# A change to a kernel

A Trainium2 kernel in Tile for eight cores. Each change is traced through the code before it is run; then its result is given, and at the end why.

## The inputs

From the reference program:

~~~python
kernel_name = 'mk_xattn_ffn_d1_seqx_r4_89651b'
~~~

The reference program's inputs, by name, type and shape, before any split over the cores:

~~~text
x: bfloat16 [4, 512, 256]
ctx_1024: bfloat16 [4, 512, 256]
L0_xattn_Wq: bfloat16 [256, 256]
L0_xattn_bq: bfloat16 [256]
L0_xattn_Wk: bfloat16 [256, 256]
L0_xattn_bk: bfloat16 [256]
L0_xattn_Wv: bfloat16 [256, 256]
L0_xattn_bv: bfloat16 [256]
L0_xattn_Wo: bfloat16 [256, 256]
L0_xattn_bo: bfloat16 [256]
L0_ffn_gate_w: bfloat16 [8, 256]
L0_ffn_gate_b: bfloat16 [8]
L0_ffn_w0: bfloat16 [8, 512, 256]
L0_ffn_b0: bfloat16 [8, 512]
L0_ffn_w1: bfloat16 [8, 512, 256]
L0_ffn_b1: bfloat16 [8, 512]
L0_ffn_w2: bfloat16 [8, 256, 512]
L0_ffn_b2: bfloat16 [8, 256]
~~~

## The kernel

This version passes the check below.

~~~python
import numpy as np
from concourse import bass, mybir
BF = mybir.dt.bfloat16
F16 = mybir.dt.float16
F32 = mybir.dt.float32
ALU = mybir.AluOpType
ACT = mybir.ActivationFunctionType
AX = mybir.AxisListType
GROUP = [list(range(8))]
def input_shard_spec():
    cores = ("core_a", "core_b", "hbm")
    batch = ("core_a", "core_b")
    return {
        "x": (batch, None, None),
        "ctx_1024": (batch, None, None),
        "L0_ffn_w0": (cores, None, None),
        "L0_ffn_w1": (cores, None, None),
        "L0_ffn_w2": (cores, None, None),
    }
def _tables():
    t = np.arange(256)
    blocks = []
    for f in (np.arange(2, 257, 2), np.arange(1, 256, 2)):
        ang = 2 * np.pi * (np.outer(t, f) % 512) / 512
        sin = np.sin(ang)
        sin[:, f == 256] = 0.0
        blocks.append((np.cos(ang), sin, np.where(f == 256, 0.5, 1.0)))
    fwd = np.stack([np.concatenate([c, s], axis=1) for c, s, _ in blocks], axis=1) / 16.0
    fwd = fwd.reshape(2, 128, 2, 256).transpose(1, 0, 2, 3)
    inv = np.stack([(m * w).T / 16.0 for i in range(2) for m, w in ((b[i], b[2]) for b in blocks)], axis=0)
    inv = inv.transpose(1, 0, 2)
    heads = (np.arange(128)[:, None] // 16 == np.arange(8)[None, :]).astype(np.float64)
    heads = np.stack([heads, -heads], axis=1)
    sgn = np.zeros((2, 128, 6, 16))
    for half in range(2):
        for blk, v in enumerate((1, 1 - 2 * half, 1, 1 - 2 * half, -1, 2 * half - 1)):
            sgn[half, :, blk] = 16.0 * v
    first = np.concatenate([fwd.reshape(128, 1024), np.eye(128), heads.reshape(128, 16)], axis=1)
    c = lambda a: np.ascontiguousarray(a).astype(np.float16)
    return c(first), c(inv), c(sgn)
def kernel(tc, ins, outs):
    nc = tc.nc
    first_np, inv_np, sgn_np = _tables()
    first_d = nc.inline_tensor(first_np, name="dft_fwd")
    inv_d = nc.inline_tensor(inv_np, name="dft_inv")
    sgn_d = nc.inline_tensor(sgn_np, name="half_sign")
    ET = mybir.EngineType
    with tc.sbuf_pool(name="sb", bufs=1) as sb, tc.sbuf_pool(name="wk", bufs=3) as wk, tc.psum_pool(
        name="ps", bufs=6
    ) as ps, tc.psum_pool(name="po", bufs=2) as po, tc.manual_schedule(
        engines={ET.PE, ET.Activation, ET.DVE, ET.SP}
    ):
        def bank(shape, dt, name):
            return ps.tile(shape, dt, name=name, tag="b")
        def copy(eng, dst, src):
            if eng is nc.scalar:
                nc.scalar.copy(dst, src)
            else:
                eng.tensor_copy(dst, src)
        x = sb.tile([128, 4, 256], BF, name="x")
        ctx = sb.tile([128, 4, 256], BF, name="ctx")
        first = sb.tile([128, 1168], F16, name="first")
        fwd = first[:, 0:1024].rearrange("p (a e c) -> p a e c", a=2, e=2)
        id16 = first[:, 1024:1152]
        heads = first[:, 1152:1168].rearrange("p (s h) -> p s h", s=2)
        inv = sb.tile([128, 4, 256], F16, name="inv")
        sgn = sb.tile([128, 6, 16], F16, name="sgn")
        xo = sb.tile([128, 2, 256], BF, name="xo")
        id32 = sb.tile([128, 128], F32, name="id32")
        idneg = sb.tile([16, 16], F16, name="idneg")
        idbf = sb.tile([128, 128], BF, name="idbf")
        wq, wk_, wv, wo = (sb.tile([128, 2, 256], BF, name="nat" + n) for n in "qkvo")
        wnat = [wq, wk_, wv, wo]
        rows = sb.tile([80, 128], BF, name="rows")
        bv = sb.tile([1, 256], BF, name="bv")
        bo = sb.tile([1, 256], BF, name="bo")
        b2 = sb.tile([8, 256], BF, name="b2")
        gbb = sb.tile([128, 8], BF, name="gbb")
        w0n = sb.tile([128, 4, 256], BF, name="w0n")
        w1n = sb.tile([128, 4, 256], BF, name="w1n")
        w2n = sb.tile([128, 2, 512], BF, name="w2n")
        def rows128(ap):
            return ap.rearrange("(a p) d -> p a d", p=128)
        nc.sync.dma_start(out=x[:], in_=rows128(ins["x"][0]))
        nc.scalar.dma_start(out=ctx[:], in_=rows128(ins["ctx_1024"][0]))
        nc.sync.dma_start(out=first[:], in_=first_d[:, :])
        for i, n in ((1, "Wk"), (0, "Wq")):
            nc.sync.dma_start(out=wnat[i][:], in_=rows128(ins["L0_xattn_" + n]))
        nc.sync.dma_start(out=w0n[:], in_=rows128(ins["L0_ffn_w0"][0]))
        nc.sync.dma_start(out=w1n[:], in_=rows128(ins["L0_ffn_w1"][0]))
        nc.sync.dma_start(out=inv[:], in_=inv_d[:, :, :])
        nc.sync.dma_start(out=wv[:], in_=rows128(ins["L0_xattn_Wv"]))
        nc.sync.dma_start(out=w2n[:], in_=rows128(ins["L0_ffn_w2"][0]))
        nc.sync.dma_start(out=rows[0:32], in_=ins["L0_ffn_b0"].rearrange("e (k p) -> (e k) p", p=128))
        nc.sync.dma_start(out=rows[32:64], in_=ins["L0_ffn_b1"].rearrange("e (k p) -> (e k) p", p=128))
        nc.sync.dma_start(out=rows[64:80], in_=ins["L0_ffn_gate_w"].rearrange("e (k p) -> (e k) p", p=128))
        nc.sync.dma_start(out=bv[:], in_=ins["L0_xattn_bv"][None, :])
        half = nc.sync.partition_id() & 1
        nc.sync.dma_start(out=sgn[:], in_=sgn_d[bass.ds(half, 1)].rearrange("o p b h -> (o p) b h"))
        nc.sync.dma_start(out=wo[:], in_=rows128(ins["L0_xattn_Wo"]))
        nc.sync.dma_start(out=xo[:], in_=rows128(ins["x"][0, bass.ds(half * 256, 256), :]))
        nc.sync.dma_start(out=bo[:], in_=ins["L0_xattn_bo"][None, :])
        nc.sync.dma_start(out=b2[:], in_=ins["L0_ffn_b2"][:, :])
        nc.sync.dma_start(out=gbb[:], in_=ins["L0_ffn_gate_b"][None, :].broadcast_to([128, 8]))
        warm = sb.tile([128, 256], F16, name="warm")
        nc.vector.memset(warm[:], 0.0)
        eps = sb.tile([128, 1], F32, name="eps")
        nc.vector.memset(eps[:], 1e-5)
        one = sb.tile([128, 1], F16, name="one")
        nc.vector.memset(one[:], 1.0)
        row1 = sb.tile([16, 128], F32, name="row1")
        nc.vector.memset(row1[:], 1.0)
        row1b = sb.tile([1, 128], BF, name="row1b")
        nc.vector.memset(row1b[:], 1.0)
        mhalf = sb.tile([128, 2], F32, name="mhalf")
        nc.gpsimd.memset(mhalf[:], -0.5)
        two = sb.tile([128, 2, 8], F32, name="two")
        nc.gpsimd.memset(two[:], 3.0e38)
        tiny = sb.tile([128, 4], F32, name="tiny")
        nc.scalar.activation(tiny[:, 0:1], eps[:], ACT.Sqrt)
        def fill(n):
            p = bank([128, 256], F32, "fill")
            for _ in range(n):
                nc.tensor.matmul(p[:], warm[:, 0:128], warm[:], start=True, stop=True)
        fill(26)
        st = sb.tile([128, 4, 6], F32, name="st")
        mv = sb.tile([128, 4, 2], F32, name="mv")
        sd = sb.tile([128, 4], F32, name="sd")
        rs = sb.tile([128, 4], F32, name="rs")
        nmr = sb.tile([128, 4], F32, name="nmr")
        ceo = sb.tile([128, 2, 2, 256], F16, name="ceo")
        xeo = sb.tile([128, 2, 2, 256], F16, name="xeo")
        xn = sb.tile([128, 4, 256], F16, name="xn")
        nc.gpsimd.tensor_copy(idbf[:], id16)
        nc.gpsimd.tensor_tensor(ceo[:, 1], ctx[:, 0:2], ctx[:, 2:4], ALU.subtract)
        nc.gpsimd.tensor_copy(id32[:], id16)
        nc.gpsimd.tensor_scalar(idneg[:], id16[0:16, 0:16], -1.0, None, ALU.mult)
        for a in range(4):
            nc.vector.bn_stats(st[:, a], x[:, a])
        nc.vector.tensor_tensor(ceo[:, 0], ctx[:, 0:2], ctx[:, 2:4], ALU.add)
        for a in range(4):
            nc.vector.bn_aggr(mv[:, a], st[:, a])
        nc.scalar.activation(sd[:], mv[:, :, 1], ACT.Sqrt, bias=eps[:])
        nc.vector.reciprocal(rs[:], sd[:])
        nc.vector.scalar_tensor_tensor(nmr[:], mv[:, :, 0], -1.0, rs[:], ALU.mult, ALU.mult)
        for a in (2, 3):
            nc.scalar.activation(xn[:, a], x[:, a], ACT.Identity, bias=nmr[:, a : a + 1], scale=rs[:, a : a + 1])
        for a in (0, 1):
            nc.vector.tensor_scalar(xn[:, a], x[:, a], mv[:, a, 0:1], rs[:, a : a + 1], ALU.subtract, ALU.mult)
        nc.vector.tensor_tensor(xeo[:, 0], xn[:, 0:2], xn[:, 2:4], ALU.add)
        nc.vector.tensor_tensor(xeo[:, 1], xn[:, 0:2], xn[:, 2:4], ALU.subtract)
        wT = [sb.tile([128, 2, 256], F16, name="wT%d" % i) for i in range(4)]
        wop = sb.tile([128, 2, 256], BF, name="wop")
        def transpose_w(i, eng):
            pt = bank([128, 2, 2, 128], BF, "pt")
            for a in range(2):
                for b in range(2):
                    src = wop[:, a] if i == 3 else wnat[i][:, a]
                    nc.tensor.transpose(pt[:, b, a], src[:, b * 128 : (b + 1) * 128], idbf[:])
            src, dst = pt[:].rearrange("p b a c -> p b (a c)"), wT[i][:]
            if i == 2:
                src, dst = src.rearrange("p b (h d) -> p b h d", d=16), dst.rearrange("p b (d h) -> p b h d", h=16)
            copy(eng, dst, src)
        xh = sb.tile([128, 2, 2, 2, 128], F16, name="xh")
        ch = sb.tile([128, 2, 2, 2, 128], F16, name="ch")
        def forward(src, dst, engs):
            for k in range(2):
                p = bank([128, 2, 256], F32, "pf")
                for eo in range(2):
                    for a in range(2):
                        nc.tensor.matmul(
                            p[:, eo],
                            src[:, eo, a, k * 128 : (k + 1) * 128],
                            fwd[:, a, eo],
                            start=(a == 0),
                            stop=(a == 1),
                        )
                copy(
                    engs[k],
                    dst[:, k].rearrange("p c e f -> p e c f"),
                    p[:].rearrange("p e (c f) -> p e c f", c=2),
                )
        q = sb.tile([128, 2, 512], F16, name="q")
        kk = sb.tile([128, 2, 512], F16, name="kk")
        v = sb.tile([128, 4, 256], F16, name="v")
        def project(i, src, dst, engs):
            for c in range(2):
                p = bank([128, 512], F32, "pq")
                for k in range(2):
                    nc.tensor.matmul(
                        p[:],
                        wT[i][:, k, c * 128 : (c + 1) * 128],
                        src[:, k].rearrange("p c e f -> p (c e f)"),
                        start=(k == 0),
                        stop=(k == 1),
                    )
                copy(engs[c], dst[:, c], p[:])
        mine = sb.tile([128, 2048], BF, name="mine")
        mine2 = sb.tile([128, 1024], BF, name="mine2")
        every = sb.tile([128, 8, 2048], BF, name="every")
        every2 = sb.tile([128, 8, 1024], BF, name="every2")
        m0 = mine[:, 0:1024].rearrange("p (k h) -> p k h", k=2)
        m1 = mine[:, 1024:2048].rearrange("p (k h) -> p k h", k=2)
        m2 = mine2[:].rearrange("p (k d) -> p k d", k=4)
        def transpose_e(src, dst, na, nb, engs):
            for b in range(nb):
                pt = bank([128, na, 128], BF, "pt")
                for a in range(na):
                    nc.tensor.transpose(pt[:, a], src[:, a, b * 128 : (b + 1) * 128], idbf[:])
                copy(engs[b], dst[:, b, :], pt[:].rearrange("p a c -> p (a c)"))
        forward(ceo, ch, (nc.scalar, nc.scalar))
        transpose_w(1, nc.scalar)
        transpose_w(0, nc.vector)
        forward(xeo, xh, (nc.vector, nc.scalar))
        project(1, ch, kk, (nc.scalar, nc.scalar))
        transpose_e(w0n, m0, 4, 2, (nc.vector, nc.scalar))
        project(0, xh, q, (nc.vector, nc.scalar))
        transpose_e(w1n, m1, 4, 2, (nc.scalar, nc.scalar))
        transpose_w(2, nc.scalar)
        fill(3)
        nc.scalar.activation(tiny[:, 1:2], sd[:, 0:1], ACT.Exp)
        z1 = sb.tile([128, 2, 512], F16, name="z1")
        z2 = sb.tile([128, 2, 512], F16, name="z2")
        pr = bank([128, 4, 16], F32, "pr")
        for c in range(2):
            nc.vector.tensor_mul(z1[:, c], q[:, c], kk[:, c])
            nc.vector.tensor_mul(z2[:, c, 0:256], q[:, c, 0:256], kk[:, c, 256:512])
            nc.vector.tensor_mul(z2[:, c, 256:512], q[:, c, 256:512], kk[:, c, 0:256])
        for c in range(2):
            hs = slice(c * 8, c * 8 + 8)
            for eo in range(2):
                co = slice(eo * 128, eo * 128 + 128)
                si = slice(256 + eo * 128, 256 + eo * 128 + 128)
                nc.tensor.matmul(pr[:, eo, hs], z1[:, c, co], heads[:, 0], start=True, stop=False)
                nc.tensor.matmul(pr[:, eo, hs], z1[:, c, si], heads[:, 0], start=False, stop=True)
                nc.tensor.matmul(pr[:, 2 + eo, hs], z2[:, c, co], heads[:, 1], start=True, stop=False)
                nc.tensor.matmul(pr[:, 2 + eo, hs], z2[:, c, si], heads[:, 0], start=False, stop=True)
        r = sb.tile([128, 4, 16], F16, name="r")
        rneg = sb.tile([128, 2, 16], F16, name="rneg")
        nc.vector.tensor_copy(r[:], pr[:])
        nc.vector.tensor_scalar(rneg[:], pr[:].rearrange("p (c e) h -> p e c h", e=2)[:, 1], -1.0, None, ALU.mult)
        pcs = [bank([16, 256], F32, "pc") for hf in range(2)]
        for hf in range(2):
            for k in range(4):
                lhs = rneg[:, k // 2] if (hf == 1 and k % 2 == 1) else r[:, k]
                nc.tensor.matmul(pcs[hf][:], lhs, inv[:, k, :], start=(k == 0), stop=(k == 3))
        m16 = sb.tile([16, 16], F32, name="m16")
        m8 = sb.tile([16, 8], F32, name="m8")
        for hf in range(2):
            nc.vector.max(m16[:, 8 * hf : 8 * hf + 8], pcs[hf][:])
        nc.vector.max(m8[:], m16[:])
        nm = sb.tile([16, 1], F32, name="nm")
        nc.vector.tensor_scalar(nm[:], m8[:, 0:1], -1.0, None, ALU.mult)
        ex = sb.tile([16, 512], F32, name="ex")
        for hf in range(2):
            nc.scalar.activation(ex[:, hf * 256 : hf * 256 + 256], pcs[hf][:], ACT.Exp, bias=nm[:])
        for g in range(2):
            p = bank([128, 2, 256], F32, "pv")
            for f in range(2):
                for k in range(2):
                    nc.tensor.matmul(p[:, f], ch[:, k, g, f], wT[2][:, k, :], start=(k == 0), stop=(k == 1))
            nc.scalar.copy(v[:, 2 * g : 2 * g + 2], p[:])
        pm = bank([128, 2], F32, "pm")
        for k in range(2):
            for a in range(2):
                nc.tensor.matmul(
                    pm[:, k : k + 1],
                    ceo[:, 0, a, k * 128 : (k + 1) * 128],
                    one[:],
                    start=(a == 0),
                    stop=(a == 1),
                )
        mctx = sb.tile([128, 2], F16, name="mctx")
        nc.scalar.mul(mctx[:], pm[:], 1.0 / 512)
        nc.gpsimd.tensor_copy(
            wop[:].rearrange("p a (d h) -> p a d h", h=16), wo[:].rearrange("p a (h d) -> p a d h", d=16)
        )
        bvp = sb.tile([1, 256], BF, name="bvp")
        nc.gpsimd.tensor_copy(bvp[:].rearrange("p (d h) -> p d h", h=16), bv[:].rearrange("p (h d) -> p d h", d=16))
        s = sb.tile([16, 512], F16, name="s")
        ssum = sb.tile([16, 2], F32, name="ssum")
        for hf in range(2):
            hs = slice(hf * 256, hf * 256 + 256)
            nc.vector.scalar_tensor_tensor(
                s[:, hs], pcs[hf][:], m8[:, 2:3], ex[:, hs], ALU.is_ge, ALU.mult, accum_out=ssum[:, hf : hf + 1]
            )
        dg = sb.tile([16, 2, 16], F32, name="dg")
        for hf in range(2):
            nc.vector.tensor_scalar(dg[:, hf], id32[0:16, 0:16], ssum[:, hf : hf + 1], None, ALU.mult)
        fill(9)
        pst = bank([128, 2, 2, 16], F32, "pst")
        for eo in range(2):
            for a in range(2):
                nc.tensor.matmul(
                    pst[:, eo, a], s[:, a * 128 : (a + 1) * 128], id16[0:16, 0:16], start=True, stop=False
                )
                nc.tensor.matmul(
                    pst[:, eo, a],
                    s[:, 256 + a * 128 : 384 + a * 128],
                    idneg[:] if eo else id16[0:16, 0:16],
                    start=False,
                    stop=True,
                )
        psum = bank([128, 16], F32, "psum")
        for hf in range(2):
            nc.tensor.matmul(psum[:], row1[:], dg[:, hf], start=(hf == 0), stop=(hf == 1))
        sT = sb.tile([128, 2, 2, 16], F16, name="sT")
        nc.vector.tensor_copy(sT[:], pst[:])
        rsum = sb.tile([128, 16], F32, name="rsum")
        nc.vector.reciprocal(rsum[:], psum[:])
        sgr = sb.tile([128, 6, 16], F32, name="sgr")
        nc.vector.tensor_mul(sgr[:], sgn[:], rsum[:, None, :].broadcast_to([128, 6, 16]))
        psf = bank([128, 4, 16], F32, "psf")
        for cs in range(2):
            for eo in range(2):
                for a in range(2):
                    nc.tensor.matmul(
                        psf[:, 2 * cs + eo],
                        fwd[:, a, eo, cs * 128 : (cs + 1) * 128],
                        sT[:, eo, a],
                        start=(a == 0),
                        stop=(a == 1),
                    )
        sf = sb.tile([128, 6, 16], F16, name="sf")
        nc.vector.tensor_mul(sf[:, 0:4], psf[:], sgr[:, 0:4])
        nc.vector.tensor_mul(sf[:, 4:6], psf[:, 2:4], sgr[:, 4:6])
        pm = bank([128, 2], F32, "pm")
        for c in range(2):
            nc.tensor.matmul(pm[:, c : c + 1], bvp[:, c * 128 : (c + 1) * 128], one[0:1, :], start=True, stop=False)
            for k in range(2):
                nc.tensor.matmul(
                    pm[:, c : c + 1],
                    wT[2][:, k, c * 128 : (c + 1) * 128],
                    mctx[:, k : k + 1],
                    start=False,
                    stop=(k == 1),
                )
        vb = sb.tile([128, 2], F32, name="vb")
        nc.scalar.copy(vb[:], pm[:])
        transpose_w(3, nc.scalar)
        transpose_e(w2n, m2, 2, 4, (nc.scalar,) * 4)
        with tc.collective(replica_groups=GROUP, shared_outs=[every[:], every2[:]], sems=2) as cc:
            ra, rb = cc.sems
            inc = cc.remote_dma_broadcast_einops(every[:], mine[:], remote_sem=ra, repeat="R p f -> S p R f")
            inc2 = cc.remote_dma_broadcast_einops(every2[:], mine2[:], remote_sem=rb, repeat="R p f -> S p R f")
            cc.wait_inc(ra, inc, acquire=[every[:]])
            cc.wait_inc(rb, inc2, acquire=[every2[:]])
        cols = sb.tile([128, 64], F32, name="cols")
        gw = sb.tile([128, 2, 8], BF, name="gw")
        pt = bank([128, 80], BF, "pt")
        nc.tensor.transpose(pt[:], rows[:], idbf[0:80, 0:80])
        nc.scalar.copy(cols[:], pt[:, 0:64])
        nc.scalar.copy(gw[:], pt[:, 64:80].rearrange("p (e k) -> p k e", k=2))
        nc.scalar.activation(tiny[0:16, 2:3], ex[:, 0:1], ACT.Silu)
        pws = [po.tile([128, 256], F32, name="pw", tag="o") for a in range(2)]
        for a in range(2):
            nc.tensor.matmul(pws[a][:], idbf[:], xo[:, a], start=True, stop=False)
            nc.tensor.matmul(pws[a][:], row1b[:], bo[:], start=False, stop=False)
        y = sb.tile([128, 4, 256], F16, name="y")
        t = sb.tile([128, 4, 256], F16, name="t")
        def dh(ap):
            return ap.rearrange("p e (d h) -> p e d h", h=16)
        def spread(ap):
            return ap[:, :, None, :].broadcast_to([128, 2, 16, 16])
        sr, si, sn = spread(sf[:, 0:2]), spread(sf[:, 2:4]), spread(sf[:, 4:6])
        vr, vi = dh(v[:, 0:2]), dh(v[:, 2:4])
        at = sb.tile([128, 2, 256], F16, name="at")
        pas = [bank([128, 256], F32, "pa") for c in range(2)]
        parts = ((y[:, 0:2], vr, sr, 0), (t[:, 0:2], vi, sn, 0), (y[:, 2:4], vi, sr, 2), (t[:, 2:4], vr, si, 2))
        for i, (dst, vv, ss, k0) in enumerate(parts):
            nc.vector.tensor_mul(dh(dst), vv, ss)
            if i == 2:
                fill(1)
            for c in range(2):
                for k in range(2):
                    nc.tensor.matmul(
                        pas[c][:],
                        dst[:, k, c * 128 : (c + 1) * 128],
                        inv[:, k0 + k, :],
                        start=(i == 0 and k == 0),
                        stop=(i == 3 and k == 1),
                    )
        nc.scalar.activation(at[:, 0], pas[0][:], ACT.Identity, bias=vb[:, 0:1])
        nc.vector.tensor_scalar(at[:, 1], pas[1][:], vb[:, 1:2], None, ALU.add)
        xm = sb.tile([128, 2, 256], F32, name="xm")
        st2 = sb.tile([128, 2, 6], F32, name="st2")
        mv2 = sb.tile([128, 2, 2], F32, name="mv2")
        ve2 = sb.tile([128, 2], F32, name="ve2")
        rs2 = sb.tile([128, 2], F32, name="rs2")
        xn2 = sb.tile([128, 2, 256], F32, name="xn2")
        xtb = sb.tile([128, 2, 256], BF, name="xtb")
        xlo = sb.tile([128, 2, 256], BF, name="xlo")
        fill(4)
        for a in range(2):
            for c in range(2):
                nc.tensor.matmul(
                    pws[a][:], at[:, c, a * 128 : (a + 1) * 128], wT[3][:, c, :], start=False, stop=(c == 1)
                )
            nc.vector.bn_stats(st2[:, a], pws[a][:])
            nc.vector.bn_aggr(mv2[:, a], st2[:, a])
            nc.vector.tensor_scalar(ve2[:, a : a + 1], mv2[:, a, 1:2], 1e-5, None, ALU.add)
            nc.gpsimd.tensor_tensor(rs2[:, a : a + 1], ve2[:, a : a + 1], mhalf[:, 0:1], ALU.pow)
        for a in range(2):
            nc.vector.tensor_scalar(xn2[:, a], pws[a][:], mv2[:, a, 0:1], rs2[:, a : a + 1], ALU.subtract, ALU.mult)
        for a in range(2):
            nc.scalar.copy(xm[:, a], pws[a][:])
        fill(16)
        pxs = [bank([128, 256], F32, "px") for k in range(2)]
        for a in range(2):
            if a == 1:
                fill(3)
            for k in range(2):
                nc.tensor.transpose(
                    pxs[k][:, a * 128 : (a + 1) * 128], xn2[:, a, k * 128 : (k + 1) * 128], id32[:]
                )
        nc.scalar.copy(xtb[:, 0], pxs[0][:])
        nc.vector.tensor_copy(xtb[:, 1], pxs[1][:])
        for k in range(2):
            nc.vector.tensor_sub(xlo[:, k], pxs[k][:], xtb[:, k])
        G = sb.tile([128, 2, 8], F32, name="G")
        acc = sb.tile([128, 2, 256], F32, name="acc")
        gT = sb.tile([8, 2, 128], F16, name="gT")
        lg = sb.tile([128, 2, 8], F32, name="lg")
        g8 = sb.tile([128, 2, 8], F32, name="g8")
        rep = sb.tile([128, 2, 8], F32, name="rep")
        sel = sb.tile([128, 2, 8], F32, name="sel")
        top = sb.tile([128, 2, 8], F32, name="top")
        dd = sb.tile([128, 2], F32, name="dd")
        th = sb.tile([128, 2], F32, name="th")
        w2g = sb.tile([128, 2], F32, name="w2g")
        def gate_logits():
            p = bank([128, 2, 8], F32, "pg")
            for a in range(2):
                for i in range(4):
                    xt = (xtb if i < 2 else xlo)[:, i % 2, a * 128 : (a + 1) * 128]
                    nc.tensor.matmul(p[:, a], xt, gw[:, i % 2, :], start=(i == 0), stop=(i == 3))
            nc.vector.tensor_add(lg[:], p[:], gbb[:, None, :].broadcast_to([128, 2, 8]))
            for a in range(2):
                nc.vector.max(g8[:, a], lg[:, a])
            nc.vector.tensor_sub(dd[:], g8[:, :, 0], g8[:, :, 1])
            nc.scalar.activation(th[:], dd[:], ACT.Tanh, scale=0.5)
        def gate_weights():
            nc.vector.tensor_copy(two[:, :, 0:2], g8[:, :, 0:2])
            for a in range(2):
                nc.vector.match_replace(rep[:, a], two[:, a], lg[:, a], -3.0e38)
            nc.vector.tensor_tensor(sel[:], rep[:], lg[:], ALU.not_equal)
            nc.vector.tensor_scalar(w2g[:], th[:], -0.5, 0.5, ALU.mult, ALU.add)
            for a in range(2):
                nc.vector.tensor_scalar(
                    top[:, a], lg[:, a], g8[:, a, 0:1], th[:, a : a + 1], ALU.is_equal, ALU.mult
                )
                nc.vector.scalar_tensor_tensor(G[:, a], top[:, a], w2g[:, a : a + 1], sel[:, a], ALU.add, ALU.mult)
        def gate_bias():
            pgt = bank([8, 2, 128], F32, "pgt")
            for a in range(2):
                nc.tensor.transpose(pgt[:, a], G[:, a], id32[:])
            nc.vector.tensor_copy(gT[:], pgt[:])
            return
        def gate_bias2():
            pb = bank([128, 2, 256], F32, "pb")
            for a in range(2):
                nc.tensor.matmul(pb[:, a], gT[:, a], b2[:], start=True, stop=True)
            nc.vector.tensor_add(acc[:], pb[:], xm[:])
        ob = sb.tile([128, 2, 256], BF, name="ob")
        acts = {}
        def hidden(e, j):
            w0T = every[:, e, 0:1024].rearrange("p (k h) -> p k h", k=2)
            w1T = every[:, e, 1024:2048].rearrange("p (k h) -> p k h", k=2)
            if j == 0:
                acts[e] = wk.tile([128, 4, 256], BF, name="act")
            hb = slice(j * 128, (j + 1) * 128)
            p1 = bank([128, 256], F32, "p1")
            for k in range(2):
                nc.tensor.matmul(p1[:], w1T[:, k, hb], xtb[:, k, :], start=(k == 0), stop=(k == 1))
            sl = wk.tile([128, 256], BF, name="sl")
            nc.scalar.activation(sl[:], p1[:], ACT.Silu, bias=cols[:, 32 + 4 * e + j : 33 + 4 * e + j])
            p0 = bank([128, 256], F32, "p0")
            for k in range(2):
                nc.tensor.matmul(p0[:], w0T[:, k, hb], xtb[:, k, :], start=(k == 0), stop=(k == 1))
            nc.vector.scalar_tensor_tensor(
                acts[e][:, j], p0[:], cols[:, 4 * e + j : 4 * e + j + 1], sl[:], ALU.add, ALU.mult
            )
        def output(e, a):
            w2T = every2[:, e].rearrange("p (k d) -> p k d", k=4)
            pf = po.tile([128, 256], F32, name="pfo", tag="o")
            for j in range(4):
                nc.tensor.matmul(
                    pf[:], acts[e][:, j, a * 128 : (a + 1) * 128], w2T[:, j, :], start=(j == 0), stop=(j == 3)
                )
            dst = ob[:, a] if e == 7 else acc[:, a]
            nc.vector.scalar_tensor_tensor(dst, pf[:], G[:, a, e : e + 1], acc[:, a], ALU.mult, ALU.add)
        hidden(0, 0)
        hidden(0, 1)
        gate_logits()
        hidden(0, 2)
        hidden(0, 3)
        hidden(1, 0)
        gate_weights()
        hidden(1, 1)
        gate_bias()
        hidden(1, 2)
        hidden(1, 3)
        gate_bias2()
        for e in range(2, 9):
            if e < 8:
                hidden(e, 0)
            if e == 2:
                output(0, 0)
                output(0, 1)
                hidden(2, 1)
            output(e - 1, 0)
            if e < 8 and e != 2:
                hidden(e, 1)
            output(e - 1, 1)
            if e < 8:
                hidden(e, 2)
                hidden(e, 3)
        res = sb.tile([128, 8, 512], BF, name="res")
        with tc.collective(replica_groups=GROUP, shared_outs=[res[:]], sems=1) as cc:
            (recv,) = cc.sems
            inc = cc.remote_dma_broadcast_einops(
                res[:], ob[:].rearrange("p a d -> p (a d)"), remote_sem=recv, repeat="R p f -> S p R f"
            )
            cc.wait_inc(recv, inc, acquire=[res[:]])
        nc.sync.dma_start(
            out=outs[0].rearrange("b (u a p) d -> p (b u) a d", a=2, p=128),
            in_=res[:].rearrange("p r (a d) -> p r a d", a=2),
        )
~~~

## The check

Each version is built for the chip and then run in the instruction-level simulator with its race detector on. The run must end, and the outputs must be finite and agree with the reference within bounds. A version can fail by a data race, a semaphore race, a deadlock, NaN or inf, wrong values, a read of memory that it has not written, or a refusal by the build. The simulator fills memory that was never written with NaN and refuses most reads of bytes that still belong to an earlier tile. Tile gives a tile its slot at its first write; tiles of one tag take their slots in the order in which the code first writes them, while other ready work may be reordered; a deadlock over slots is found when the kernel is built.

## Change 1, to the kernel above

~~~diff
--- before.py
+++ after.py
@@ -6,6 +6,7 @@
 ALU = mybir.AluOpType
 ACT = mybir.ActivationFunctionType
 AX = mybir.AxisListType
+ND = 2
 GROUP = [list(range(8))]
 def input_shard_spec():
     cores = ("core_a", "core_b", "hbm")
@@ -37,12 +38,15 @@
             sgn[half, :, blk] = 16.0 * v
     first = np.concatenate([fwd.reshape(128, 1024), np.eye(128), heads.reshape(128, 16)], axis=1)
     c = lambda a: np.ascontiguousarray(a).astype(np.float16)
-    return c(first), c(inv), c(sgn)
+    tri = np.triu(np.ones((128, 128)))
+    slots = np.broadcast_to(np.arange(1, 257)[None, :], (128, 256))
+    return c(first), c(inv), c(sgn), c(np.concatenate([tri, slots], axis=1))
 def kernel(tc, ins, outs):
     nc = tc.nc
-    first_np, inv_np, sgn_np = _tables()
+    first_np, inv_np, sgn_np, aux_np = _tables()
     first_d = nc.inline_tensor(first_np, name="dft_fwd")
     inv_d = nc.inline_tensor(inv_np, name="dft_inv")
+    aux_d = nc.inline_tensor(aux_np, name="slot_tables")
     sgn_d = nc.inline_tensor(sgn_np, name="half_sign")
     ET = mybir.EngineType
     with tc.sbuf_pool(name="sb", bufs=1) as sb, tc.sbuf_pool(name="wk", bufs=3) as wk, tc.psum_pool(
@@ -65,6 +69,8 @@
         heads = first[:, 1152:1168].rearrange("p (s h) -> p s h", s=2)
         inv = sb.tile([128, 4, 256], F16, name="inv")
         sgn = sb.tile([128, 6, 16], F16, name="sgn")
+        aux = sb.tile([128, 384], F16, name="aux")
+        tri, slots = aux[:, 0:128], aux[:, 128:384]
         xo = sb.tile([128, 2, 256], BF, name="xo")
         id32 = sb.tile([128, 128], F32, name="id32")
         idneg = sb.tile([16, 16], F16, name="idneg")
@@ -100,14 +106,16 @@
         nc.sync.dma_start(out=wo[:], in_=rows128(ins["L0_xattn_Wo"]))
         nc.sync.dma_start(out=xo[:], in_=rows128(ins["x"][0, bass.ds(half * 256, 256), :]))
         nc.sync.dma_start(out=bo[:], in_=ins["L0_xattn_bo"][None, :])
+        nc.sync.dma_start(out=aux[:], in_=aux_d[:, :])
         nc.sync.dma_start(out=b2[:], in_=ins["L0_ffn_b2"][:, :])
         nc.sync.dma_start(out=gbb[:], in_=ins["L0_ffn_gate_b"][None, :].broadcast_to([128, 8]))
         warm = sb.tile([128, 256], F16, name="warm")
         nc.vector.memset(warm[:], 0.0)
         eps = sb.tile([128, 1], F32, name="eps")
         nc.vector.memset(eps[:], 1e-5)
-        one = sb.tile([128, 1], F16, name="one")
-        nc.vector.memset(one[:], 1.0)
+        ones = sb.tile([128, 128], F16, name="ones")
+        nc.vector.memset(ones[:], 1.0)
+        one = ones[:, 0:1]
         row1 = sb.tile([16, 128], F32, name="row1")
         nc.vector.memset(row1[:], 1.0)
         row1b = sb.tile([1, 128], BF, name="row1b")
@@ -266,7 +274,7 @@
                 nc.tensor.matmul(
                     pm[:, k : k + 1],
                     ceo[:, 0, a, k * 128 : (k + 1) * 128],
-                    one[:],
+                    one,
                     start=(a == 0),
                     stop=(a == 1),
                 )
@@ -326,7 +334,7 @@
         nc.vector.tensor_mul(sf[:, 4:6], psf[:, 2:4], sgr[:, 4:6])
         pm = bank([128, 2], F32, "pm")
         for c in range(2):
-            nc.tensor.matmul(pm[:, c : c + 1], bvp[:, c * 128 : (c + 1) * 128], one[0:1, :], start=True, stop=False)
+            nc.tensor.matmul(pm[:, c : c + 1], bvp[:, c * 128 : (c + 1) * 128], ones[0:1, 0:1], start=True, stop=False)
             for k in range(2):
                 nc.tensor.matmul(
                     pm[:, c : c + 1],
@@ -418,16 +426,20 @@
         for k in range(2):
             nc.vector.tensor_sub(xlo[:, k], pxs[k][:], xtb[:, k])
         G = sb.tile([128, 2, 8], F32, name="G")
-        acc = sb.tile([128, 2, 256], F32, name="acc")
         gT = sb.tile([8, 2, 128], F16, name="gT")
         lg = sb.tile([128, 2, 8], F32, name="lg")
         g8 = sb.tile([128, 2, 8], F32, name="g8")
         rep = sb.tile([128, 2, 8], F32, name="rep")
-        sel = sb.tile([128, 2, 8], F32, name="sel")
+        sel = sb.tile([128, 2, 8], F16, name="sel")
         top = sb.tile([128, 2, 8], F32, name="top")
         dd = sb.tile([128, 2], F32, name="dd")
         th = sb.tile([128, 2], F32, name="th")
         w2g = sb.tile([128, 2], F32, name="w2g")
+        slot = sb.tile([128, 2, 8], F16, name="slot")
+        most = sb.tile([1, 1], mybir.dt.int32, name="most")
+        xnb = sb.tile([128, 2, 256], BF, name="xnb")
+        for a in range(2):
+            nc.gpsimd.tensor_copy(xnb[:, a], xn2[:, a])
         def gate_logits():
             p = bank([128, 2, 8], F32, "pg")
             for a in range(2):
@@ -437,35 +449,46 @@
             nc.vector.tensor_add(lg[:], p[:], gbb[:, None, :].broadcast_to([128, 2, 8]))
             for a in range(2):
                 nc.vector.max(g8[:, a], lg[:, a])
+            nc.vector.tensor_copy(two[:, :, 0:2], g8[:, :, 0:2])
+            for a in range(2):
+                nc.vector.match_replace(rep[:, a], two[:, a], lg[:, a], -3.0e38)
+            nc.vector.tensor_tensor(sel[:], rep[:], lg[:], ALU.not_equal)
             nc.vector.tensor_sub(dd[:], g8[:, :, 0], g8[:, :, 1])
             nc.scalar.activation(th[:], dd[:], ACT.Tanh, scale=0.5)
+        def gate_slots():
+            p = bank([128, 3, 8], F32, "pos")
+            nc.tensor.matmul(p[:, 0], tri, sel[:, 0], start=True, stop=True)
+            nc.tensor.matmul(p[:, 1], ones[:], sel[:, 0], start=True, stop=False)
+            nc.tensor.matmul(p[:, 1], tri, sel[:, 1], start=False, stop=True)
+            for a in range(2):
+                nc.tensor.matmul(p[0:1, 2], one, sel[:, a], start=(a == 0), stop=(a == 1))
+            nc.vector.tensor_mul(slot[:], p[:, 0:2], sel[:])
+            nc.vector.reduce_max(most[:], p[0:1, 2, ND:8], axis=AX.X)
         def gate_weights():
-            nc.vector.tensor_copy(two[:, :, 0:2], g8[:, :, 0:2])
-            for a in range(2):
-                nc.vector.match_replace(rep[:, a], two[:, a], lg[:, a], -3.0e38)
-            nc.vector.tensor_tensor(sel[:], rep[:], lg[:], ALU.not_equal)
             nc.vector.tensor_scalar(w2g[:], th[:], -0.5, 0.5, ALU.mult, ALU.add)
             for a in range(2):
                 nc.vector.tensor_scalar(
                     top[:, a], lg[:, a], g8[:, a, 0:1], th[:, a : a + 1], ALU.is_equal, ALU.mult
                 )
                 nc.vector.scalar_tensor_tensor(G[:, a], top[:, a], w2g[:, a : a + 1], sel[:, a], ALU.add, ALU.mult)
+        pout = []
         def gate_bias():
             pgt = bank([8, 2, 128], F32, "pgt")
             for a in range(2):
                 nc.tensor.transpose(pgt[:, a], G[:, a], id32[:])
             nc.vector.tensor_copy(gT[:], pgt[:])
-            return
         def gate_bias2():
-            pb = bank([128, 2, 256], F32, "pb")
-            for a in range(2):
-                nc.tensor.matmul(pb[:, a], gT[:, a], b2[:], start=True, stop=True)
-            nc.vector.tensor_add(acc[:], pb[:], xm[:])
+            for a in range(2):
+                pout.append(po.tile([128, 256], F32, name="pout", tag="o"))
+                nc.tensor.matmul(pout[a][:], gT[:, a], b2[:], start=True, stop=False)
         ob = sb.tile([128, 2, 256], BF, name="ob")
         acts = {}
-        def hidden(e, j):
+        def weights(e):
             w0T = every[:, e, 0:1024].rearrange("p (k h) -> p k h", k=2)
             w1T = every[:, e, 1024:2048].rearrange("p (k h) -> p k h", k=2)
+            return w0T, w1T, every2[:, e].rearrange("p (k d) -> p k d", k=4)
+        def hidden(e, j):
+            w0T, w1T, _ = weights(e)
             if j == 0:
                 acts[e] = wk.tile([128, 4, 256], BF, name="act")
             hb = slice(j * 128, (j + 1) * 128)
@@ -480,41 +503,143 @@
             nc.vector.scalar_tensor_tensor(
                 acts[e][:, j], p0[:], cols[:, 4 * e + j : 4 * e + j + 1], sl[:], ALU.add, ALU.mult
             )
+        yd = {}
         def output(e, a):
-            w2T = every2[:, e].rearrange("p (k d) -> p k d", k=4)
-            pf = po.tile([128, 256], F32, name="pfo", tag="o")
+            w2T = weights(e)[2]
+            pf = bank([128, 256], F32, "pfo")
             for j in range(4):
                 nc.tensor.matmul(
                     pf[:], acts[e][:, j, a * 128 : (a + 1) * 128], w2T[:, j, :], start=(j == 0), stop=(j == 3)
                 )
-            dst = ob[:, a] if e == 7 else acc[:, a]
-            nc.vector.scalar_tensor_tensor(dst, pf[:], G[:, a, e : e + 1], acc[:, a], ALU.mult, ALU.add)
+            yd[e, a] = wk.tile([128, 256], F16, name="yd")
+            nc.scalar.mul(yd[e, a][:], pf[:], G[:, a, e : e + 1])
+        def add_dense(e, a):
+            nc.tensor.matmul(pout[a][:], id16, yd[e, a][:], start=False, stop=False)
+        NC = 8 - ND
+        class Pack:
+            def __init__(self, first, n):
+                self.first, self.n = first, n
+                self.P = sb.tile([128, 2, NC, 128], BF, name="P%d" % first)
+                self.PG = sb.tile([128, 2, NC, 128], F16, name="PG%d" % first)
+                self.W = sb.tile([128, 2, NC, 128], F16, name="W%d" % first)
+                self.xe = sb.tile([128, 2, NC, 128], BF, name="xe%d" % first)
+                self.acts, self.ye = {}, {}
+            def select(self):
+                sl = slots[:, self.first : self.first + 128]
+                for a in range(2):
+                    nc.vector.tensor_tensor(
+                        self.P[:, a],
+                        sl[:, None, :].broadcast_to([128, NC, 128]),
+                        slot[:, a, ND:8, None].broadcast_to([128, NC, 128]),
+                        ALU.is_equal,
+                    )
+            def weigh(self, eng):
+                for a in range(2):
+                    eng.tensor_tensor(
+                        self.PG[:, a], self.P[:, a], G[:, a, ND:8, None].broadcast_to([128, NC, 128]), ALU.mult
+                    )
+            def gather(self, h, engs):
+                es = slice(h * (NC // 2), (h + 1) * (NC // 2))
+                for k in range(2):
+                    p = bank([128, NC // 2, 128], F32, "px2")
+                    for a in range(2):
+                        nc.tensor.matmul(
+                            p[:], xnb[:, a, k * 128 : (k + 1) * 128], self.P[:, a, es], start=(a == 0), stop=(a == 1)
+                        )
+                    copy(engs[k], self.xe[:, k, es], p[:])
+            def transposes(self, a, eng):
+                p = bank([128, NC, 128], F16, "pW")
+                for i in range(NC):
+                    nc.tensor.transpose(p[:, i], self.PG[:, a, i], id16)
+                copy(eng, self.W[:, a], p[:])
+            def hidden(self, i):
+                e = ND + i
+                w0T, w1T, _ = weights(e)
+                p1 = bank([128, 4, 128], F32, "p1c")
+                p0 = bank([128, 4, 128], F32, "p0c")
+                act = self.acts[i] = wk.tile([128, 4, 128], BF, name="actc")
+                sl = wk.tile([128, 4, 128], BF, name="slc")
+                for w, p in ((w1T, p1), (w0T, p0)):
+                    for j in range(4):
+                        hb = slice(j * 128, (j + 1) * 128)
+                        for k in range(2):
+                            nc.tensor.matmul(p[:, j], w[:, k, hb], self.xe[:, k, i], start=(k == 0), stop=(k == 1))
+                        if p is p1:
+                            nc.scalar.activation(
+                                sl[:, j], p1[:, j], ACT.Silu, bias=cols[:, 32 + 4 * e + j : 33 + 4 * e + j]
+                            )
+                        else:
+                            nc.vector.scalar_tensor_tensor(
+                                act[:, j], p0[:, j], cols[:, 4 * e + j : 4 * e + j + 1], sl[:, j], ALU.add, ALU.mult
+                            )
+            def output(self, i, eng):
+                w2T = weights(ND + i)[2]
+                p = bank([128, 256], F32, "py")
+                for j in range(4):
+                    nc.tensor.matmul(p[:], self.acts[i][:, j], w2T[:, j, :], start=(j == 0), stop=(j == 3))
+                self.ye[i] = wk.tile([128, 256], F16, name="ye")
+                copy(eng, self.ye[i][:], p[:])
+            def put_back(self, i, dst, start, stop):
+                for a in range(2):
+                    nc.tensor.matmul(dst[a][:], self.W[:, a, i], self.ye[i][:], start=start, stop=stop)
+        main = Pack(0, 128)
         hidden(0, 0)
         hidden(0, 1)
         gate_logits()
         hidden(0, 2)
+        gate_slots()
+        main.select()
         hidden(0, 3)
+        gate_weights()
+        main.weigh(nc.gpsimd)
         hidden(1, 0)
-        gate_weights()
         hidden(1, 1)
-        gate_bias()
+        main.gather(0, (nc.scalar, nc.vector))
         hidden(1, 2)
         hidden(1, 3)
+        output(0, 0)
+        output(0, 1)
+        gate_bias()
+        output(1, 0)
+        output(1, 1)
         gate_bias2()
-        for e in range(2, 9):
-            if e < 8:
-                hidden(e, 0)
-            if e == 2:
-                output(0, 0)
-                output(0, 1)
-                hidden(2, 1)
-            output(e - 1, 0)
-            if e < 8 and e != 2:
-                hidden(e, 1)
-            output(e - 1, 1)
-            if e < 8:
-                hidden(e, 2)
-                hidden(e, 3)
+        for e in range(ND):
+            for a in range(2):
+                add_dense(e, a)
+        main.hidden(0)
+        main.gather(1, (nc.scalar, nc.vector))
+        main.transposes(0, nc.scalar)
+        main.transposes(1, nc.vector)
+        main.hidden(1)
+        main.output(0, nc.scalar)
+        main.hidden(2)
+        main.output(1, nc.vector)
+        main.put_back(0, pout, False, False)
+        count = nc.values_load(most[:], engines=[ET.PE, ET.Activation, ET.DVE], min_val=0, max_val=256)
+        with tc.If(count > 128):
+            more = Pack(128, 128)
+            more.select()
+            more.weigh(nc.vector)
+            for h in range(2):
+                more.gather(h, (nc.scalar, nc.vector))
+            more.transposes(0, nc.scalar)
+            more.transposes(1, nc.vector)
+            for i in range(NC):
+                more.hidden(i)
+                more.output(i, nc.scalar)
+                pm = [bank([128, 256], F32, "pmore") for a in range(2)]
+                more.put_back(i, pm, True, True)
+                for a in range(2):
+                    nc.vector.tensor_add(xm[:, a], xm[:, a], pm[a][:])
+        for i in range(3, NC):
+            main.hidden(i)
+            main.output(i - 1, nc.vector if i % 2 else nc.scalar)
+            main.put_back(i - 2, pout, False, False)
+        main.output(NC - 1, nc.scalar)
+        main.put_back(NC - 2, pout, False, False)
+        main.put_back(NC - 1, pout, False, True)
+        for a in range(2):
+            nc.vector.tensor_add(ob[:, a], pout[a][:], xm[:, a])
         res = sb.tile([128, 8, 512], BF, name="res")
         with tc.collective(replica_groups=GROUP, shared_outs=[res[:]], sems=1) as cc:
             (recv,) = cc.sems
~~~

### Trace

1. The diff, hunk by hunk.
 - `ND = 2`: the number of experts kept dense.
 - `_tables` returns a fourth table, `triu` ones (128) beside the numbers 1..256, loaded into `aux` (128 x 384 F16).
 - `one` becomes column 0 of `ones` [128,128] F16; two matmul operands are renamed.
 - `acc` goes; `sel` becomes F16; `slot`, `most` (int32) and `xnb` (BF) are new.
 - `match_replace` and `sel` move into `gate_logits`; `gate_slots` adds bank "pos".
 - `gate_bias2` opens `pout` on tag "o" (2 slots), with no stop.
 - Dense `output` moves to tag "b" and writes `yd` (wk, 3 slots); `add_dense` accumulates it.
 - `Pack` adds P, PG, W, xe, tags "actc", "slc", "ye", and banks "px2", "pW", "p1c", "p0c", "py".
 - The main loop is rewritten, with `values_load` and a `tc.If` between its halves.

2. Is each new name written before it is read? `aux` is loaded by `nc.sync.dma_start(out=aux[:], in_=aux_d[:, :])`, and Tile orders `tri` and `slots` behind it. `ones` comes from its memset. `xnb` is copied from both halves of `xn2`. `two` has its memset to 3.0e38 and then its first two columns from `g8`, now inside `gate_logits`, after `nc.vector.max`. No stale read here.

3. Do the slot numbers come out right? `tri[k,m]` is 1 for k <= m, so `tri.T @ sel[:,0]` is an inclusive prefix count for tokens 0..127. `p[:,1]` starts with ones times `sel[:,0]` (the first half's total) and adds the prefix of the second half: up to 256, exact in F16. Multiplying by `sel` gives 0 to unselected tokens, which matches no entry of 1..256. Partition 0 of `p[:,2]` holds totals; `most` takes experts 2..7.

4. Do the three regions of "pos" disturb one another? The Trainium skill's PSUM page says that `first_mm` clears bits over the whole bank and quadrant, not data. Region 0 is finished before region 1 starts, region 1 adds its second matmul before region 2 starts, and region 2 closes likewise. Only `p[0:1, 2, ND:8]` is read of the third, which is written. The accumulations stay whole.

5. Operand rules. `tensor_mul(slot, p, sel)` has one PSUM input. GpSimd gets `xn2` and P, G, PG, all in SBUF. Transposes of PG (F16) go into "pW" in F16: 6 x 128 x 2 = 1536 bytes. "px2" is 3 x 128 x 4 = 1536 bytes with N = 384; "p1c" is exactly 2048. `nc.scalar.mul` with a [128,1] F32 column matches the per-partition scale that ScalarE takes. `reduce_max` into int32 is a maximum, not a sum; any builder refusal of it is not in the printed lines.

6. Is the gather right? `xnb[:, a, k]` is token by feature, `P[:, a, es]` token by slot; the sum over a = 0, 1 gives feature by slot in `xe[:, k]`. Each filled slot picks one token, so it equals that token's bf16 column in `xtb`. W is PG transposed, slot by token, so `put_back` gives token by 256, already weighted by G. Empty slots have zero weight and finite `ye`. Values agree.

7. Is `pout` one sound accumulation? For each a: `gT x b2` with start=True, then `add_dense` for e = 0, 1, then `put_back` for i = 0 before the If. Loop i = 3 puts back 1, i = 4 puts back 2, i = 5 puts back 3; afterwards 4, then 5 with stop=True. All six appear once. Each `pout[a]` has its own bank, and no other start touches it. The final add reads PSUM `pout` and SBUF `xm`, which replaces `acc`'s part.

8. Does `yd` deadlock? Four tiles (0,0), (0,1), (1,0), (1,1) share three slots, and all four are written by ScalarE before any `add_dense` appears in the code. The fourth `nc.scalar.mul` needs the slot of (0,0), whose only reader is `add_dense(0, 0)`. On TensorE, between the matmuls of `output(1, 1)` and that reader, stand only the `gate_bias2` matmuls. They need `gT`, copied by VectorE from "pgt" earlier, and the two "o" slots, freed once the `pws` reads (ending with the `xm` copies) finish. None waits on the fourth mul. `pf` of (1,1) holds one bank of six meanwhile, and no new bank is asked for before `add_dense`. ScalarE stalls, TensorE runs on, the slot frees. This is a stall rather than a cycle, provided that the order is held per engine, as `manual_schedule(engines=...)` reads.

9. Other slot counts. At the If, `acts[2]` and `ye[1]` of `main` are still live. Inside it, each i writes one "actc" and one "ye", both consumed in the same trip. Slots come from a free pool, so the two free slots of each tag serve all six trips; only a strict ring would block at the third. After it, i = 3: `acts[3]` beside `acts[2]`; `ye[2]` beside `ye[1]`. i = 5 and the tail also hold at most two or three. "slc" closes within `hidden`.

10. Banks inside `Pack.hidden`: TensorE writes `p1[:, 1]` while ScalarE may read `p1[:, 0]` in the same bank. Tile serializes two engines on one bank of a tensor, so no collision remains; clearing bits leaves finished region 0's data intact.

11. The If. `values_load` names PE, Activation and DVE; the body uses only those, since `more.weigh(nc.vector)` avoids GpSimd. `more` covers slots 129..256, enough for 256 tokens, and adds to `xm`, which is read only at the end. If skipped, nothing after it reads a tile of `more`. How the builder balances semaphores over the branch is not printed; Tile generates them.

12. Space: two Packs take 4 x 3072 bytes each, 24 KiB; with `every` at 32 KiB and `every2` at 16 KiB among the rest, the total stays well below the usable 208 KiB.

13. Weighing: no certain fault appeared. The riskiest new access is the fourth `yd` write, closed by `add_dense(0, 0)` depending on nothing behind it; next is the slot use across the If, closed by the free pool. Remaining doubt lies in the int32 `reduce_max` and the branch. The forecast is a pass; a deadlock over slots would be the likeliest failure.

Verdict before the run: it passes the check (chance of passing: 70 in 100).

### Result

The version deadlocked.

~~~text
concourse.bass_interp.DeadlockException: Deadlock detected!
Tile actc_941 (needed by I-898, BassTileConditionalBlock from kernel.py::619) is waiting for a slot of tag 'actc' (without tag= or offset=, a tile's tag is its name) of pool 'wk' (bufs=3); only 1 of that tag's slots is held (by actc_851), but this control-flow block can't start until as many are free as its body uses.
If the tiles on a line above must be live at the same time, raise bufs= for their tag or give some of them another tag.
Core 0, ins I-1189, InstMatmult from kernel.py::566 deadlocked waiting for instruction I-898, BassTileConditionalBlock from kernel.py::619 to start in instruction I-1189
Core 0, ins I-1189, InstMatmult from kernel.py::566 deadlocked waiting for instruction I-1182, InstMatmult from kernel.py::584 to start in instruction I-1189
Core 0, ins I-1190, InstMatmult from kernel.py::566 deadlocked waiting for instruction I-1189, InstMatmult from kernel.py::566 to start in instruction I-1190
Core 0, ins I-1190, InstMatmult from kernel.py::566 deadlocked waiting for instruction I-1182, InstMatmult from kernel.py::584 to start in instruction I-1190
Core 0, ins I-1191, InstActivation from kernel.py::568 deadlocked waiting for instruction I-1190, InstMatmult from kernel.py::566 to complete in instruction I-1191
Core 0, ins I-1191, InstActivation from kernel.py::568 deadlocked waiting for instruction I-1150, InstActivation from kernel.py::568 to start in instruction I-1191
Core 0, ins I-1191, InstActivation from kernel.py::568 deadlocked waiting for instruction I-898, BassTileConditionalBlock from kernel.py::619 to start in instruction I-1191
Core 0, ins I-1191, InstActivation from kernel.py::568 deadlocked waiting for instruction I-1182, InstMatmult from kernel.py::584 to start in instruction I-1191
Core 0, ins I-1192, InstMatmult from kernel.py::566 deadlocked waiting for instruction I-1191, InstActivation from kernel.py::568 to complete in instruction I-1192
[cut]
~~~

## Trying a fix

The message says that the conditional block I-898, `with tc.If(count > 128)`, needs a slot for actc_941 but cannot start until as many 'actc' slots are free as its body uses; actc_851 holds one of three. `main.hidden(2)` writes `acts[2]` before the block, and its reader `main.output(2)` stands in the loop after it, so actc_851 is likely that tile. The body writes six "actc" tiles, likely claiming all three slots: two are free, and the third frees only after the block. Step 9's free-pool argument misses that entry rule. "ye" repeats the slip: `main.ye[1]` waits for its `put_back` while the body writes six. No "slc" tile stays live. A repair must leave each body tag fully free at entry. Tags per `Pack` do so without reordering the pipeline across the branch.

~~~diff
--- before.py
+++ after.py
@@ -558,5 +558,5 @@
                 p1 = bank([128, 4, 128], F32, "p1c")
                 p0 = bank([128, 4, 128], F32, "p0c")
-                act = self.acts[i] = wk.tile([128, 4, 128], BF, name="actc")
+                act = self.acts[i] = wk.tile([128, 4, 128], BF, name="actc%d" % self.first)
                 sl = wk.tile([128, 4, 128], BF, name="slc")
                 for w, p in ((w1T, p1), (w0T, p0)):
@@ -578,5 +578,5 @@
                 for j in range(4):
                     nc.tensor.matmul(p[:], self.acts[i][:, j], w2T[:, j, :], start=(j == 0), stop=(j == 3))
-                self.ye[i] = wk.tile([128, 256], F16, name="ye")
+                self.ye[i] = wk.tile([128, 256], F16, name="ye%d" % self.first)
                 copy(eng, self.ye[i][:], p[:])
             def put_back(self, i, dst, start, stop):
~~~

The block then asks for "actc128" and "ye128", which nothing outside holds, and for "slc" and "b", whose earlier tiles all have their last reader before it. The second set of slots costs 3 x 1024 + 3 x 512 bytes, 4.5 KiB per partition, on roughly 170 KiB. No order changes. A second fault may have been hidden: the int32 maximum, the load of `count`, or synchronisation around the branch. A pass is more likely than not. Chance of passing: 77 in 100.

The patched version passed the check.

The pass bears out that separate tags clear the slot wait, and shows that neither the int32 maximum, the load of `count` nor the branch hid a second fault in this check; the version was not run on a chip. The printed lines do not say whether any core's `count` exceeded 128, so the pass may not have run the body of the If. The try asks for each body tag to be fully free at entry, which is stricter than the message: it asks only for as many free slots as the body uses, and it also names raising `bufs=`, which was not tried. The patch cures the fault for the check and keeps every part of the change, at the price of 4.5 KiB per partition. The `ye` hunk was not tested alone, so its need is not proven.

## Why change 1 failed

The rule that decides the case comes from the message: a control-flow block starts only when as many slots of a tag are free as its body uses. A tile whose last reader has to come after the block therefore must not hold a slot that the block needs. Before the change the kernel had no `tc.If`, so each tile of pool `wk` claimed its slot singly, at its own first write.

On a chip. The build stops while the instructions are being ordered, so no program exists and nothing reaches a chip.

The trace in hindsight. Step 9 went wrong. It counted `acts[2]` and `ye[1]` as live at the If, then concluded: "the two free slots of each tag serve all six trips; only a strict ring would block at the third." That assumes that a tile inside the block needs its slot free only at its own first write, as in straight-line code. The shared names in `Pack.hidden` and `Pack.output`, with `main.output(i - 1, ...)` first reached behind the If at i = 3, were in view before the run.

Step 11 checked the block's engines and not its slots. Step 13 repeated the free-pool argument, though it did name a slot deadlock as the likeliest failure.

Step 8's conclusion holds: the patched version keeps four `yd` tiles on three slots. The int32 `reduce_max` doubted in step 13 also stands there.

To carry over. When an If is placed in the middle of a software pipeline, list every tile live across it that the body itself does not use and compare its tag with the tags of the tiles that the body first writes: the block needs the slots for these free before it starts, so a held tile of that kind whose last reader has to come after the block deadlocks the build if it leaves fewer slots of its tag free than they need.
